# A change to a kernel

A Trainium2 kernel in raw Bass. Each change is traced through the code before it is run; then its result is given, and at the end why.

## The inputs

From the reference program:

~~~python
kernel_name = 'mk_adj_preln_d2_adj_r2_72ab54'
_drawn_inputs = setup_inputs
def setup_inputs(seed: int=0):
    np.random.seed(seed)
    _w = jnp.asarray
    def _rec_inputs():
        import jax
        import jax.numpy as jnp
        _gk = jax.random.key(seed)
        x = -0.0002928 + 1 * jax.random.normal(jax.random.fold_in(_gk, 1), (4096, 256), jnp.float32)
        _a = jax.random.bernoulli(jax.random.fold_in(_gk, 2), 0.00195312, (4096, 4096))
        adj = _a.astype(jnp.int32)
        return (x, adj)
    x, adj = _rec_inputs()
    def _L0_gnn_setup():
        import jax, jax.numpy as jnp
        import numpy as np
        N, D_IN, D_OUT = (4096, 256, 256)
        key = jax.random.key(seed)
        ks = jax.random.split(key, 8)
        scale_in = 1.0 / np.sqrt(D_IN)
        scale_cat = 1.0 / np.sqrt(2 * D_OUT)
        return {'x': jax.random.normal(ks[0], (N, D_IN), dtype=jnp.float32), 'adj': jax.random.randint(ks[1], (N, N), 0, 2, dtype=jnp.int32), 'W_self': jax.random.uniform(ks[2], (D_IN, D_OUT), jnp.float32, -scale_in, scale_in), 'b_self': jax.random.uniform(ks[3], (D_OUT,), jnp.float32, -scale_in, scale_in), 'W_nb': jax.random.uniform(ks[4], (D_IN, D_OUT), jnp.float32, -scale_in, scale_in), 'b_nb': jax.random.uniform(ks[5], (D_OUT,), jnp.float32, -scale_in, scale_in), 'W_comb': jax.random.uniform(ks[6], (2 * D_OUT, D_OUT), jnp.float32, -scale_cat, scale_cat), 'b_comb': jax.random.uniform(ks[7], (D_OUT,), jnp.float32, -scale_cat, scale_cat)}
    _L0_gnn_all = _L0_gnn_setup()
    _L0_gnn_in = {k: v for k, v in _L0_gnn_all.items() if k in ('W_self', 'b_self', 'W_nb', 'b_nb', 'W_comb', 'b_comb')}
    del _L0_gnn_all
    def _L1_gnn_setup():
        import jax, jax.numpy as jnp
        import numpy as np
        NEG_SLOPE = 0.2
        N, IN_DIM, OUT_DIM, N_HEADS = (2048, 256, 256, 4)
        D_K = OUT_DIM // N_HEADS
        key = jax.random.key(seed)
        k1, k2, k3, k4, k5 = jax.random.split(key, 5)
        H = jax.random.normal(k1, (N, IN_DIM), dtype=jnp.float32)
        A = jax.random.randint(k2, (N, N), 0, 2, dtype=jnp.int32)
        W = jax.random.normal(k3, (IN_DIM, OUT_DIM), dtype=jnp.float32) * (1.0 / np.sqrt(IN_DIM))
        a_l = jax.random.normal(k4, (N_HEADS, D_K), dtype=jnp.float32) * 0.1
        a_r = jax.random.normal(k5, (N_HEADS, D_K), dtype=jnp.float32) * 0.1
        return {'H': H, 'A': A, 'W': W, 'a_l': a_l, 'a_r': a_r}
    _L1_gnn_all = _L1_gnn_setup()
    _L1_gnn_in = {k: v for k, v in _L1_gnn_all.items() if k in ('W', 'a_l', 'a_r')}
    del _L1_gnn_all
    return {'x': x, 'adj': adj, 'L0_gnn_W_self': _L0_gnn_in['W_self'], 'L0_gnn_b_self': _L0_gnn_in['b_self'], 'L0_gnn_W_nb': _L0_gnn_in['W_nb'], 'L0_gnn_b_nb': _L0_gnn_in['b_nb'], 'L0_gnn_W_comb': _L0_gnn_in['W_comb'], 'L0_gnn_b_comb': _L0_gnn_in['b_comb'], 'L1_gnn_W': _L1_gnn_in['W'], 'L1_gnn_a_l': _L1_gnn_in['a_l'], 'L1_gnn_a_r': _L1_gnn_in['a_r']}
def setup_inputs(seed=0):
    import zlib
    import numpy as np
    out = dict(_drawn_inputs(seed))
    spreads = {}
    factors = {'L0_gnn_b_self': 5.646, 'L0_gnn_b_nb': 5.091, 'L0_gnn_b_comb': 3.1, 'L1_gnn_a_l': 3.606}
    for name, (base, spread) in spreads.items():
        noise = np.random.default_rng([zlib.crc32(name.encode()), seed]).standard_normal(out[name].shape)
        drawn = base * np.exp(spread * noise) if base else spread * noise
        out[name] = jnp.asarray(drawn.astype(out[name].dtype))
    for name, factor in factors.items():
        out[name] = (out[name] * factor).astype(out[name].dtype)
    return out
~~~

## The kernel

This version passes the check below. Parts that the changes do not touch are left out, as marked.

~~~python
from contextlib import ExitStack
import concourse.bass as bass
from concourse import mybir
F32 = mybir.dt.float32
F16 = mybir.dt.float16
BF16 = mybir.dt.bfloat16
F8 = mybir.dt.float8e4
I32 = mybir.dt.int32
I8 = mybir.dt.int8
U8 = mybir.dt.uint8
U16 = mybir.dt.uint16
ALU = mybir.AluOpType
ACT = mybir.ActivationFunctionType
AX_X = mybir.AxisListType.X
P = 128
N = 4096
D = 256
H = 4
DK = D // H
NK = N // (2 * P)
NT = 2 * NK
ONE = 0xB8
# ... lines 23 to 25 left out
GSCALE = 16.0
# ... lines 27 to 29 left out
DV = DK + 1
STRIP = 1024
NS = N // STRIP
NJ = STRIP // P
# ... lines 34 to 40 stand in the diff
PR = 4
def build(nc, x, adj, W_self, b_self, W_nb, b_nb, W_comb, b_comb, W, a_l, a_r, out):
    own_d = nc.dram_tensor("own_scratch", (NK, P, 2 * D), F32, kind="Internal").ap()
    x1_d = nc.dram_tensor("x1_scratch", (NT, P, D), F32, kind="Internal").ap()
    wh_d = nc.dram_tensor("wh_scratch", (NT, P, D), F32, kind="Internal").ap()
    s_d = nc.dram_tensor("s_scratch", (NG, STRIP), F32, kind="Internal").ap()
# ... lines 47 to 57 stand in the diff
    with ExitStack() as ctx:
        def sb(name, shape, dt):
            return ctx.enter_context(nc.sbuf_tensor(name, shape, dt))
        def psum(name, shape, dt):
            return ctx.enter_context(nc.psum_tensor(name, shape, dt))
        def sem(name):
            return ctx.enter_context(nc.semaphore(name))
        def early(k, at, n):
            return mask[:, k, N // 2 + 2 * at:N // 2 + 2 * (at + n)].bitcast(F32)
        mask = sb("mask", [P, NK, N], U16)
        mask32 = mask[:, :, :].bitcast(I32)
        sr = sb("sr", [P, NT, 3 * H], F32)
# ... lines 70 to 77 stand in the diff
        wc = early(2, 0, 4 * D).rearrange("p (c d) -> p c d", c=4)
# ... lines 79 to 84 left out
        diagf = early(5, 2 * D, 2 * P).rearrange("p (e n) -> p e n", e=2)
        bcol = early(5, 2 * D + 2 * P, 4)
        xin = early(6, 0, 4 * D).rearrange("p (b d) -> p b d", b=2)
# ... lines 88 to 95 left out
        shift = early(13, 64, 2)
# ... lines 97 to 108 stand in the diff
        h1T = late[:, 4 * D:6 * D].bitcast(F16).rearrange("p (e h d) -> p e h d", e=2, h=2)
        wh = late[:, 6 * D:8 * D].rearrange("p (e d) -> p e d", e=2)
        wext = late[:, 8 * D:8 * D + 2 * E1].bitcast(F16).rearrange("p (h c n) -> p h c n", h=2, c=2)
        stats1 = sb("stats1", [P, 6], F32)
        mv1 = sb("mv1", [P, 2], F32)
        std1 = sb("std1", [P, 1], F32)
        rstd1 = sb("rstd1", [P, 1], F32)
# ... lines 116 to 120 left out
        at = NT * 2 * VBLK
# ... lines 122 to 126 left out
        spare = g_flat[:, at:NT * 2 * D].bitcast(F32)
        def by_head(i):
# ... lines 129 to 138 stand in the diff
        total = late[:, 0:NJ * VBLK].rearrange("p (j n) -> p j n", j=NJ)
# ... lines 140 to 153 stand in the diff
        waits_passed = sem("waits_passed")
# ... lines 155 to 159 left out
        consts = sem("consts")
# ... lines 161 to 167 left out
        x_in = [sem(f"x_in{i}") for i in range(2)]
# ... lines 169 to 177 left out
        high_ready = sem("high_ready")
# ... lines 179 to 191 stand in the diff
        x1m_ready = sem("x1m_ready")
# ... lines 193 to 205 left out
        late_out = sem("late_out")
# ... lines 207 to 212 left out
        sT_ready = sem("sT_ready")
        s_row_ready = sem("s_row_ready")
        s_out = sem("s_out")
# ... lines 216 to 240 left out
        y_ready = sem("y_ready")
        stored = sem("stored")
        def wait_pair(eng, gr, q):
# ... lines 244 to 247 left out
            if q < NQ - 1:
# ... lines 249 to 262 stand in the diff
                                 ).then_inc(bias_in, 16)
            sp.dma_start(bcomb, b_comb.rearrange("(a d) -> a d", a=1).partition_broadcast(P)
                         .rearrange("p a d -> p (a d)")).then_inc(bias_in, 16)
            sp.dma_start(w_raw[:, :, 0:D], W.rearrange("(c p) d -> p c d", p=P)).then_inc(watt_in, 16)
# ... lines 267 to 296 stand in the diff
            for e in range(2):
                sp.wait_ge(wh_out[e], 16 * CH)
# ... lines 299 to 305 stand in the diff
            def load_s(gr):
                sp.dma_start(srow[gr % 2], s_d[gr:gr + 1, :].partition_broadcast(P)
                             .rearrange("p o n -> p (o n)")).then_inc(s_in[gr % 2], 16)
            def load_x1(gr):
                if gr:
                    sp.wait_ge(y_ready, gr)
                sp.dma_start(x1s[:, :, :], x1_v[gr % NS, gr // NS]).then_inc(x1_in, 16)
            def load_wh(h):
                sp.wait_ge(tmp_ready, 2 * PIECES.index((h, 0, 2 * CH)))
# ... lines 315 to 335 stand in the diff
            sp.wait_ge(wh_mm_ready, NT)
# ... lines 337 to 348 left out
            sp.wait_ge(stored, STORES * (NG + 1))
        @block.gpsimd
# ... lines 351 to 356 stand in the diff
            nc.gpsimd.affine_select(out=ident[:, :], in_=ident[:, :], compare_op=ALU.not_equal, fill=1.0,
                                    base=0, pattern=[[-1, P]], channel_multiplier=1).then_inc(consts, 1)
            for e in range(2):
                nc.gpsimd.affine_select(out=diagf[:, e, :], in_=diagf[:, e, :], compare_op=ALU.not_equal,
# ... lines 361 to 368 stand in the diff
                    pool.dma_start(own_d[bass.ds(i * 2 + b, 1)].rearrange("o p d -> p (o d)"),
# ... lines 370 to 387 stand in the diff
                               ).then_inc(x1_out[e], 16)
            def store_wh(t, e):
                pool.wait_ge(wh_ready, t + 1)
                pool.dma_start(wh_d[bass.ds(t, 1)].rearrange("o p d -> p (o d)"), wh[:, e, :]
# ... lines 392 to 415 stand in the diff
            store_wh(NT - 2, 0)
            pool.wait_ge(agg_ready, NT)
            nc.gpsimd.memset(whx[:, :, DK:DV], VSCALE).then_inc(ones_set, 1)
        @block.tensor
        def _(pe):
# ... lines 421 to 453 left out
            def products(k, b, e):
# ... lines 455 to 463 left out
                last.then_inc(mm_ready, 1)
# ... lines 465 to 467 left out
            with pe.Fori(0, NP2 - 1) as i:
                for b in range(2):
                    products(i * 2 + (b + 1), 1 - b, 0)
                    transposes(i * 2 + (b + 2), b)
# ... lines 472 to 502 stand in the diff
                if not isinstance(t, int) or t >= 1:
                    pe.wait_ge(h1T_copied, t)
                for c in range(2):
                    last = nc.tensor.transpose(ps_h[:, c * P:(c + 1) * P], h1[:, e, c * P:(c + 1) * P], ident[:, :])
                last.then_inc(h1T_ready, 1)
            def wh_product(t, e):
                pe.wait_ge(h1T_copied, t + 1)
                if not isinstance(t, int) or t >= 1:
                    pe.wait_ge(sr_ready, t)
                for c in range(2):
                    for hp, wp in ((0, 0), (0, 1), (1, 0)):
                        last = nc.tensor.matmul(ps_w[:, 0:E1], h1T[:, e, hp, c * P:(c + 1) * P],
# ... lines 515 to 539 stand in the diff
            nc.tensor.transpose(ps_r[0:H, 0:P], rmax[:, 1, :], ident[:, :]).then_inc(rT_ready, 1)
            pe.wait_ge(rtop_step, 2)
# ... lines 542 to 557 stand in the diff
                return last
            z32 = sgn.bitcast(I32)
            with pe.Fori(0, NG) as gr:
                for q in range(NQ):
                    pe.wait_ge(val_ready, gr // NS * NQ + (q + 1))
                    pe.wait_ge(z_ready, gr * NQ + (q + 1))
                    hold(pe, waits_passed)
                    for j in range(NJ):
                        if q == 0:
                            pe.wait_ge(plus_ready, gr * NJ + (j + 1))
                            hold(pe, waits_passed)
                        branch(q, j, 1, z32, ZR)
                    pe.wait_ge(pos_ready, gr * NQ + (q + 1))
                    hold(pe, waits_passed)
                    for j in range(NJ):
                        last = branch(q, j, 0, pos, PR)
                        if q == NQ - 1:
                            last.then_inc(pe_bank, 1)
                    if q < NQ - 1:
# ... lines 577 to 582 stand in the diff
                nc.scalar.activation(std, mv[:, :, 1], ACT.Sqrt, bias=eps[:, 0:1]).then_inc(std_ready, 1)
            def norm(k, b):
# ... lines 585 to 587 left out
                for e in range(2):
                    last = nc.scalar.activation(h[:, b, e * D:(e + 1) * D], xin[:, b, e * D:(e + 1) * D], ACT.Relu,
                                                bias=shift[:, e:e + 1], scale=rstd[:, e:e + 1])
                last.then_inc(h_ready, 1)
            def high_hT(k, b):
                act.wait_ge(hT_ready, k + 1)
                nc.scalar.activation(hT[0][:, b, :], ps_hT[b][:, :], ACT.Copy).then_inc(hT_high, 1)
# ... lines 595 to 601 stand in the diff
# ... lines 602 to 613 left out
            nc.scalar.activation(wext[:, 0, :, :], w_raw, ACT.Copy, scale=WSCALE).then_inc(ab_high, 1)
            with act.Fori(0, NP2 - 1) as i:
                for b in range(2):
# ... lines 617 to 619 left out
# ... lines 620 to 633 stand in the diff
                act.wait_ge(norm1_ready, t + 1)
                if not isinstance(t, int) or t >= 2:
# ... lines 636 to 638 left out
                nc.scalar.activation(x1[:, e, :], x1[:, e, :], ACT.Copy, bias=-1.0).then_inc(x1m_ready, 1)
            def high_h1T(t, e):
                act.wait_ge(h1T_ready, t + 1)
                nc.scalar.activation(h1T[:, e, 0, :], ps_h[:, 0:D], ACT.Copy).then_inc(h1T_high, 1)
            def copy_wh(t, e, k):
                act.wait_ge(wh_mm_ready, t + 1)
                if not isinstance(k, int) or k:
                    act.wait_ge(wh_out[e], k * 16)
# ... lines 647 to 667 stand in the diff
            with act.Fori(2, NK - 1) as k:
# ... lines 669 to 686 left out
            def read_minus(gr):
                for j in range(NJ):
                    act.wait_ge(pe_bank, gr * NJ + (j + 1))
# ... lines 690 to 695 left out
                    nc.scalar.activation(total[:, j, :], acc[j][:, VBLK:2 * VBLK], ACT.Copy,
# ... lines 697 to 702 stand in the diff
                nc.scalar.activation(ey[:, i * NJ // 2:(i + 1) * NJ // 2, :], y[:, i * NJ // 2:(i + 1) * NJ // 2, :],
# ... lines 704 to 717 left out
# ... lines 718 to 724 stand in the diff
# ... lines 725 to 731 left out
            for gr in range(1, NG):
                for q in range(NQ):
# ... lines 734 to 745 left out
                    if q == (7 if gr % NS == 0 else 5):
                        exps(gr - 1)
# ... lines 748 to 759 stand in the diff
                dve.wait_ge(dve_step, k * 2 + 1)
                if not isinstance(k, int) or k:
                    dve.wait_ge(h_ready, k)
                hold(dve, waits_passed)
                for e in range(2):
                    last = nc.vector.bn_aggr(mv[:, e, :], stats[:, e, :])
                last.then_inc(var_ready, 1)
# ... lines 767 to 776 left out
            def outputs(k, b, i):
                if not isinstance(i, int) or i:
                    dve.wait_ge(own_out[b], i * 16)
                for e in range(2):
                    bank = ps_mm[2 * b + e]
# ... lines 782 to 790 stand in the diff
# ... lines 791 to 793 left out
            nc.vector.tensor_copy(bwide, bcol.unsqueeze(2).to_broadcast([P, 4, P])).then_inc(bwide_ready, 1)
# ... lines 795 to 820 left out
            nc.vector.scalar_tensor_tensor(wext[:, 1, :, :], w_raw, WSCALE, wext[:, 0, :, :],
                                           ALU.mult, ALU.subtract).then_inc(ab_ready, 1)
            dve.wait_ge(ab_ready, 4)
            def two_pairs(i):
                for b in range(2):
                    variances(i * 2 + (b + 2), b, i + 1)
                    low_hT(i * 2 + (b + 1), 1 - b)
# ... lines 828 to 879 stand in the diff
                dve.wait_ge(h1T_high, t + 1)
# ... lines 881 to 911 stand in the diff
                if gr == NG:
# ... lines 913 to 931 left out
            def pos_of(gr, q):
# ... lines 933 to 940 stand in the diff
# ... lines 941 to 973 left out
            def sums(gr):
                dve.wait_ge(plus_ready, (gr + 2) * NJ)
                nc.vector.tensor_tensor(total[:, :, 0:DV], total[:, :, 0:DV], total[:, :, DV:VBLK], ALU.add
                                        ).then_inc(num_ready, 1)
            def denominators(gr):
                dve.wait_ge(num_ready, gr + 1)
                nc.vector.tensor_scalar(den[:, 0, :], total[:, :, DK], 1e-30, None, ALU.max).then_inc(den_step, 1)
                dve.wait_ge(den_step, gr * 2 + 1)
                nc.vector.reciprocal(den[:, 1, :], den[:, 0, :]).then_inc(den_step, 1)
# ... lines 983 to 989 stand in the diff
                                        den[:, 1, :].unsqueeze(2).to_broadcast([P, NJ, DK]), ALU.mult
# ... lines 991 to 996 left out
            def finish(gr):
                dve.wait_ge(add_step, gr + 1)
# ... lines 999 to 1012 stand in the diff
            nc.vector.tensor_reduce(rmax[:, 0, :], sr[:, 0:NT - 1, H:2 * H].rearrange("p t h -> p h t"), AX_X, ALU.max
# ... lines 1014 to 1129 left out
def hold(eng, waits_passed):
    eng.sem_inc(waits_passed, 1)
def dve_has(k, b):
    return b == 1 and k % 2 == 1
ASIGN = sum(not dve_has(k, b) for k in range(NK) for b in range(2))
# ... lines 1135 to 1140 stand in the diff
        "L0_gnn_b_comb", "L1_gnn_W", "L1_gnn_a_l", "L1_gnn_a_r"]
# ... lines 1142 to 1156 left out
~~~

## The check

Each version is built for the chip and then run in the instruction-level simulator with its race detector on. The run must end, and the outputs must be finite and agree with the reference within bounds. A version can fail by a data race, a semaphore race, a deadlock, NaN or inf, wrong values, a read of memory that it has not written, or a refusal by the build. The simulator fills memory that was never written with NaN and refuses most reads of bytes that still belong to an earlier tile. The race detector takes semaphore waits and drains, with what follows from them, as order. Queue order serves between TensorE's matmuls and transposes, except in the row-tile case below; on another engine it does not order a compute instruction's write after an earlier compute instruction's read, whatever the distance. It also counts as data races, when nothing orders them, two engines on one PSUM bank and 32-partition quadrant, reads included; two matmuls from different row tiles of one tiling mode into one bank and quadrant; and two Pool instructions in which different Q7 cores both read or both write the same 16 partitions, the cores being counted from each operand's start partition. A wait on an engine's compute instruction covers its earlier compute instructions. Most reads of SBUF or PSUM bytes last written under another tensor's name are refused, padding included.

## Change 1, to the kernel above

~~~diff
--- before.py
+++ after.py
@@ -34,7 +34,11 @@
 NG = H * NS
 VBLK = 2 * DV
 CH = 4
-STORES = 32
+UN = 4
+UP = P // UN
+STORES = 32 * UN
+GD = 2 * D + 2
+TURN = 11
 NCH = NK // CH
 NQ = NK // 2
 ZR = 8
@@ -47,11 +51,10 @@
     s0_d = nc.dram_tensor("s0_scratch", (1, STRIP), F32, kind="Internal").ap()
     x1_v = x1_d.rearrange("(s j) p (h d) -> s h p j d", j=NJ, h=H)
     wh_v = wh_d.rearrange("t p (h d) -> h p t d", h=H)
-    out_v = out.rearrange("(s k p e) (h d) -> s h e p k d", s=NS, p=P, e=2, h=H)
-    x_v = x.rearrange("(k p e) d -> k p (e d)", p=P, e=2)
-    adj_v = adj.rearrange("(k p e) m -> k p (e m)", p=P, e=2)
+    out_v = out.rearrange("(a s k i e) (h d) -> s h a e i k d", a=UN, s=NS, i=UP, e=2, h=H)
+    x_v = x.rearrange("(a k i e) d -> a k i (e d)", a=UN, i=UP, e=2)
+    adj_v = adj.rearrange("(f k j e) (a c) -> k f a j e c", f=UN, j=UP, e=2, a=UN)
     HALF = N // 2
-    HK = NK // 2
     NP2 = NK // 2
     E1 = D + 3 * H
     WS = STRIP // 2
@@ -70,8 +73,7 @@
         diag = sb("diag", [P, 2 * P], U16)
         ident = sb("ident", [P, P], F32)
         ones = sb("ones", [P, 1], F32)
-        g = sb("g", [P, NT, 2 * D], F16)
-        identb = sb("identb", [P, P], BF16)
+        g = sb("g", [P, NT, GD], F16)
         eps = sb("eps", [P, 1], F32)
         w_in = [early(i, 0, 2 * D).rearrange("p (c d) -> p c d", c=2) for i in (0, 1)]
         wT = [early(i, 2 * D, 2 * D).rearrange("p (q d) -> p q d", q=2) for i in (0, 1)]
@@ -97,12 +99,12 @@
         stage = sb("stage", [P, 2, HALF], I32)
         bits = sb("bits", [P, 2, HALF], U8)
         junk = sb("junk", [P, HALF], U8)
-        degp = sb("degp", [P, NT, 2], F32)
-        mT = sb("mT", [P, 2, N // 2], BF16)
+        stage2 = sb("stage2", [P, HALF], I32)
+        halves = [stage[:, 0, :], stage[:, 1, :], stage2[:, :]]
         rows = sb("rows", [P, 4, D], F32)
         own = rows[:, 0:2, :]
         xt = rows[:, 2:4, :]
-        deg = sb("deg", [P, 3], F32)
+        deg = sb("deg", [P, 2], F32)
         late = sb("late", [P, 4 * 2 * D + 2 * E1], F32)
         x1 = late[:, 0:2 * D].rearrange("p (e d) -> p e d", e=2)
         h1 = late[:, 2 * D:4 * D].rearrange("p (e d) -> p e d", e=2)
@@ -129,10 +131,9 @@
             return spare[:, i * H * NT:(i + 1) * H * NT].rearrange("p (h t) -> p h t", h=H)
         dr, y_c, bound = (by_head(i) for i in range(3))
         ex = spare[:, 3 * H * NT:5 * H * NT].rearrange("p (i h t) -> p i h t", i=2, h=H)
-        s_row = spare[:, 5 * H * NT:6 * H * NT]
-        s_c = by_head(6)
+        s_c = by_head(5)
         sgn = stage[:, :, :].rearrange("p f m -> p (f m)").bitcast(I8).rearrange("p (k n) -> p k n", k=ZR)
-        pos = mT[:, :, :].rearrange("p e m -> p (e m)").bitcast(I32).rearrange("p (k n) -> p k n", k=PR)
+        pos = stage2[:, :].rearrange("p (k n) -> p k n", k=PR)
         fac = junk[:, :].bitcast(F32).rearrange("p (i h t) -> p i h t", i=4, h=H)
         srow = [bits[:, :, :].rearrange("p f m -> p (f m)").bitcast(F32),
                 rows[:, :, :].rearrange("p e d -> p (e d)")]
@@ -140,14 +141,14 @@
         x1s = late[:, NJ * VBLK:NJ * (VBLK + DK)].rearrange("p (j n) -> p j n", j=NJ)
         y = late[:, NJ * (VBLK + DK):NJ * (VBLK + 2 * DK)].rearrange("p (j n) -> p j n", j=NJ)
         ey = late[:, NJ * (VBLK + 2 * DK):NJ * (VBLK + 3 * DK)].rearrange("p (j n) -> p j n", j=NJ)
+        s_row = late[0:H * NK, NJ * (VBLK + 2 * DK):NJ * (VBLK + 2 * DK) + 2 * P]
         ps_t32 = [psum(f"ps_t{i}", [P, 2 * D], F32)[:, :] for i in range(2)]
         ps_a = [psum(f"ps_a{i}", [P, 2 * D], F32) for i in range(2)]
         ps_x = [psum(f"ps_x{i}", [P, 2 * D], F32) for i in range(2)]
         ps_h = psum("ps_h", [P, 2 * D], F32)
         ps_w = psum("ps_w", [P, 2 * D], F32)
-        ps_t = [t.bitcast(BF16) for t in ps_t32]
         acc = ps_x + ps_t32 + ps_a + [ps_h, ps_w]
-        ps_s = ps_x[0][:, 0:P]
+        ps_s = ps_x[0][0:H * NK, 0:2 * P]
         ps_r = ps_x[1]
         ps_mm = ps_x + ps_a
         ps_hT = [ps_h, ps_w]
@@ -179,13 +180,10 @@
         own_ready = sem("own_ready")
         mm_free = sem("mm_free")
         own_out = [sem(f"own_out{i}") for i in range(2)]
-        stage_in = [sem(f"stage_in{i}") for i in range(2)]
+        stage_in = [sem(f"stage_in{i}") for i in range(3)]
         row_in = [sem(f"row_in{i}") for i in range(2)]
         bits_ready = sem("bits_ready")
-        deg_ready = sem("deg_ready")
-        words_ready = sem("words_ready")
-        words_copied = sem("words_copied")
-        kept = sem("kept")
+        turned = sem("turned")
         agg_ready = sem("agg_ready")
         post_step = sem("post_step")
         x1_ready = sem("x1_ready")
@@ -249,14 +247,17 @@
                 eng.wait_ge(pe_pair, gr * (NQ - 1) + q + 1)
             else:
                 eng.wait_ge(pe_bank, (gr + 1) * NJ)
+        def last_rows(eng, i, a):
+            for e in range(2):
+                eng.dma_start(out_v[NS - 1, H - 1, a, e, :, i * 2:i * 2 + 2],
+                              y[a * UP:(a + 1) * UP, i * NJ // 2:(i + 1) * NJ // 2, :]
+                              .rearrange("p (k e) d -> p e k d", e=2)[:, e]).then_inc(stored, 16)
         block = ctx.enter_context(nc.Block())
         @block.sync
         def _(sp):
-            sp.dma_start(xin[:, 0, :], x_v[0]).then_inc(x_in[0], 16)
             for i, w in enumerate((W_self, W_nb)):
                 sp.dma_start(w_in[i], w.rearrange("(c p) d -> p c d", p=P)).then_inc(wpair_in, 16)
             sp.dma_start(wc, W_comb.rearrange("(c p) d -> p c d", p=P)).then_inc(wc_in, 16)
-            sp.dma_start(xin[:, 1, :], x_v[1]).then_inc(x_in[1], 16)
             with nc.allow_non_contiguous_dma(reason="bias vectors as columns, 256 elements each"):
                 for i, b in enumerate((b_self, b_nb)):
                     sp.dma_start(bcol[:, 2 * i:2 * i + 2], b.rearrange("(c p) -> p c", p=P)
@@ -267,30 +268,30 @@
             for i, a in enumerate((a_l, a_r)):
                 sp.dma_start(abc[:, i, :], a.rearrange("(o h) d -> o (h d)", o=1).partition_broadcast(P)
                              .rearrange("p a d -> p (a d)")).then_inc(watt_in, 16)
-            def adj_rows(k, e):
-                for f in range(2):
-                    if not (isinstance(k, int) and k == 0 and e == 0):
-                        sp.wait_ge(bits_ready, (k * 2 + e) * 2 - 1 + f)
-                    sp.dma_start(stage[:, f, :],
-                                 adj_v[bass.ds(k, 1), :, e * N + f * HALF:e * N + (f + 1) * HALF]
-                                 .rearrange("o p m -> p (o m)")).then_inc(stage_in[f], 16)
-            adj_rows(0, 0)
+            def adj_rows(n):
+                if n >= 3:
+                    sp.wait_ge(bits_ready, n - 2)
+                for a in range(UN):
+                    sp.dma_start(halves[n % 3][a * UP:(a + 1) * UP, :].rearrange("p (e c) -> p e c", e=2),
+                                 adj_v[n // UN, n % UN, a]).then_inc(stage_in[n % 3], 16)
+            for n in range(3):
+                adj_rows(n)
             with sp.Fori(0, NP2 - 1) as i:
                 for b in range(2):
                     sp.wait_ge(h_ready, i * 2 + b + 1)
-                    sp.dma_start(xin[:, b, :], x_v[bass.ds(i * 2 + (b + 2), 1)].rearrange("o p d -> p (o d)")
-                                 ).then_inc(x_in[b], 16)
-            adj_rows(0, 1)
-            with sp.Fori(1, NK) as k:
-                for e in range(2):
-                    adj_rows(k, e)
+                    for a in range(UN):
+                        sp.dma_start(xin[a * UP:(a + 1) * UP, b, :],
+                                     x_v[a, bass.ds(i * 2 + (b + 2), 1)].rearrange("o i d -> (o i) d")
+                                     ).then_inc(x_in[b], 16)
+            for n in range(3, 2 * NT):
+                adj_rows(n)
             sp.wait_ge(sr_ready, NJ)
             with nc.allow_non_contiguous_dma("s is turned from a column into a row"):
-                sp.dma_start(s0_d.rearrange("o (j p) -> p (o j)", p=P),
-                             sr[:, 0:NJ, 0:1].rearrange("p j o -> p (j o)")).then_inc(late_out, 16)
-            sp.wait_ge(late_out, 16)
-            sp.wait_ge(words_ready, NT * 2)
-            sp.wait_ge(deg_ready, NT * 2)
+                for e in range(2):
+                    sp.dma_start(s0_d.rearrange("o (j p e) -> e p (o j)", p=P, e=2)[e],
+                                 sr[:, 0:NJ, 0:1].rearrange("p (j e) o -> p e (j o)", e=2)[:, e]).then_inc(late_out, 16)
+            sp.wait_ge(late_out, 32)
+            sp.wait_ge(turned, NT * 2)
             sp.dma_start(srow[0], s0_d[0:1, :].partition_broadcast(P).rearrange("p o n -> p (o n)")
                          ).then_inc(s_in[0], 16)
             sp.wait_ge(agg_ready, NT)
@@ -299,7 +300,7 @@
             sp.dma_start(whx[:, 0:2 * CH, 0:DK], wh_v[0, :, 0:2 * CH, :]).then_inc(wh_first[0], 16)
             sp.wait_ge(wh_ready, NT)
             sp.dma_start(wh_d[NT - 1], wh[:, 1, :]).then_inc(late_out, 16)
-            sp.wait_ge(late_out, 32)
+            sp.wait_ge(late_out, 48)
             for e in range(2):
                 sp.wait_ge(wh_out[e], 16 * (NK - e))
             sp.dma_start(whx[:, 2 * CH:NT, 0:DK], wh_v[0, :, 2 * CH:NT, :]).then_inc(wh_first[1], 16)
@@ -315,21 +316,21 @@
                 sp.dma_start(whx[:, :, 0:DK], wh_v[h]).then_inc(wh_in, 16)
             def store(gr):
                 sp.wait_ge(y_ready, gr + 1)
-                for e in range(2):
-                    sp.dma_start(out_v[gr % NS, gr // NS, e],
-                                 y[:, :, :].rearrange("p (k e) d -> p e k d", e=2)[:, e]).then_inc(stored, 16)
+                for a in range(UN):
+                    for e in range(2):
+                        sp.dma_start(out_v[gr % NS, gr // NS, a, e],
+                                     y[a * UP:(a + 1) * UP, :, :].rearrange("p (k e) d -> p e k d", e=2)[:, e]
+                                     ).then_inc(stored, 16)
             def store_half(i):
                 sp.wait_ge(y_ready, NG + i)
-                for e in range(2):
-                    sp.dma_start(out_v[NS - 1, H - 1, e, :, i * 2:i * 2 + 2],
-                                 y[:, i * NJ // 2:(i + 1) * NJ // 2, :].rearrange("p (k e) d -> p e k d", e=2)[:, e]
-                                 ).then_inc(stored, 16)
+                for a in range(UN // 2):
+                    last_rows(sp, i, a)
             def next_s(gr):
                 sp.wait_ge(act_signs, gr * ASIGN)
                 sp.wait_ge(dve_signs, gr * DSIGN)
                 load_s(gr + 1)
             sp.wait_ge(s_row_ready, 1)
-            sp.dma_start(s_d.rearrange("g (j p) -> (g j) p", p=P), s_row).then_inc(s_out, 16)
+            sp.dma_start(s_d.rearrange("g (j n) -> (g j) n", n=2 * P), s_row).then_inc(s_out, 16)
             sp.wait_ge(s_out, 16)
             sp.wait_ge(x1_ready, NT)
             load_s(1)
@@ -351,6 +352,7 @@
         def _(pool):
             nc.gpsimd.memset(ident[:, :], 0.0).then_inc(zeroed, 1)
             nc.gpsimd.memset(diagf, 0.0).then_inc(zeroed, 1)
+            nc.gpsimd.memset(g[:, :, 2 * D:2 * D + 1], 1.0)
             nc.gpsimd.memset(ones[:, :], 1.0)
             nc.gpsimd.memset(eps[:, :], EPS).then_inc(consts, 1)
             pool.wait_ge(zeroed, 2)
@@ -361,8 +363,7 @@
                                         fill=float(ONE << (8 * e)), base=0, pattern=[[-1, P]],
                                         channel_multiplier=1).then_inc(consts, 1)
             pool.wait_ge(consts, 4)
-            nc.gpsimd.tensor_copy(identb[:, :], ident[:, :]).then_inc(consts, 1)
-            nc.gpsimd.tensor_copy(diag[:, :], diagf.rearrange("p e n -> p (e n)")).then_inc(consts, 1)
+            nc.gpsimd.tensor_copy(diag[:, :].rearrange("p (n e) -> p e n", e=2), diagf).then_inc(consts, 1)
             with pool.Fori(0, NP2) as i:
                 for b in range(2):
                     pool.wait_ge(own_ready, (i * 2 + b) * 2 + 2)
@@ -370,18 +371,13 @@
                                    ownA[:, b, :]).then_inc(own_out[b], 16)
             for b in range(2):
                 pool.wait_ge(own_out[b], 16 * NP2)
-            def keep(k, e):
-                for f in range(2):
-                    pool.wait_ge(words_copied, (k * 2 + e) * 2 + (f + 1))
-                    hold(pool, waits_passed)
-                    nc.gpsimd.tensor_copy(
-                        mask32[:, f * HK:(f + 1) * HK, bass.ds((k * 2 + e) * (P // 2), P // 2)],
-                        mT[:, e, f * HK * P:(f + 1) * HK * P].bitcast(I32).rearrange("p (k n) -> p k n", k=HK)
-                    ).then_inc(kept, 1)
             def row(k, e):
-                for dst, src in ((xt, x_v), (own, own_d)):
-                    pool.dma_start(dst[:, e, :], src[bass.ds(k, 1), :, e * D:(e + 1) * D]
-                                   .rearrange("o p d -> p (o d)")).then_inc(row_in[e], 16)
+                for a in range(UN):
+                    pool.dma_start(xt[a * UP:(a + 1) * UP, e, :],
+                                   x_v[a, bass.ds(k, 1), :, e * D:(e + 1) * D].rearrange("o i d -> (o i) d")
+                                   ).then_inc(row_in[e], 16)
+                pool.dma_start(own[:, e, :], own_d[bass.ds(k, 1), :, e * D:(e + 1) * D]
+                               .rearrange("o p d -> p (o d)")).then_inc(row_in[e], 16)
             def store_x1(k, e):
                 pool.wait_ge(x1m_ready, k * 2 + (e + 1))
                 pool.dma_start(x1_d[bass.ds(k * 2 + e, 1)].rearrange("o p d -> p (o d)"), x1[:, e, :]
@@ -392,24 +388,18 @@
                                ).then_inc(wh_out[e], 16)
             row(0, 0)
             row(0, 1)
-            keep(0, 0)
-            keep(0, 1)
             store_x1(0, 0)
             row(1, 0)
             with pool.Fori(1, NK - 1) as k:
-                keep(k, 0)
                 store_x1(k - 1, 1)
                 row(k, 1)
                 store_wh(k * 2 - 2, 0)
-                keep(k, 1)
                 store_x1(k, 0)
                 row(k + 1, 0)
                 store_wh(k * 2 - 1, 1)
-            keep(NK - 1, 0)
             store_x1(NK - 2, 1)
             row(NK - 1, 1)
             store_wh(NT - 4, 0)
-            keep(NK - 1, 1)
             store_x1(NK - 1, 0)
             store_wh(NT - 3, 1)
             store_x1(NK - 1, 1)
@@ -472,31 +462,22 @@
                     products(i * 2 + (b + 1), 1 - b, 1)
             products(NK - 1, 1, 0)
             products(NK - 1, 1, 1)
-            def words(t, e):
-                for f in range(2):
-                    pe.wait_ge(bits_ready, t * 2 + (f + 1))
-                    if not isinstance(t, int) or t >= 1:
-                        pe.wait_ge(words_copied, t * 2 + (f - 1))
-                    w = bits[:, f, :].bitcast(BF16)
-                    for q in range(HK):
-                        last = nc.tensor.transpose(ps_t[f][:, q * P:(q + 1) * P], w[:, q * P:(q + 1) * P],
-                                                   identb[:, :])
-                    last.then_inc(words_ready, 1)
-            def sums(t, e, f):
-                if f == 0:
-                    pe.wait_ge(words_copied, t * 2 + 2)
-                    if not isinstance(t, int) or t >= 2:
+            def sums(t, e, first, end):
+                if first == 0:
+                    pe.wait_ge(turned, (t // 2 + 1) * UN)
+                    if t >= 2:
                         pe.wait_ge(x1_ready, t - 1)
                     hold(pe, waits_passed)
-                m = mT[:, e, :].bitcast(F8).rearrange("p (k n b) -> p k b n", k=NK, b=2)
-                for kk in range(f * HK, (f + 1) * HK):
+                for kk in range(first, end):
+                    if t == 0:
+                        pe.wait_ge(mm_free, 2 * kk + 6)
                     for b in range(2):
-                        for part in range(2):
-                            last = nc.tensor.matmul(ps_a[e][:, 0:D], m[:, kk, b, :],
-                                                    g[:, 2 * kk + b, part * D:(part + 1) * D],
-                                                    start=(kk == 0 and b + part == 0),
-                                                    stop=(kk == NK - 1 and b + part == 2))
-                if f == 1:
+                        at = bytes_of(mask32[:, kk, t // 2 * P:(t // 2 + 1) * P], e, b)
+                        nc.tensor.matmul(ps_t32[e][:, 0:D + 1], at, g[:, 2 * kk + b, D:2 * D + 1],
+                                         start=kk + b == 0, stop=kk == NK - 1 and b == 1, skip_group_check=True)
+                        last = nc.tensor.matmul(ps_t32[e][:, 0:D], at, g[:, 2 * kk + b, 0:D], start=False,
+                                                stop=kk == NK - 1 and b == 1, skip_group_check=True)
+                if end == NK:
                     last.then_inc(agg_ready, 1)
             def turn_h1(t, e):
                 pe.wait_ge(h1_ready, t + 1)
@@ -515,25 +496,13 @@
                                                 wext[:, wp, c, :], start=(c == 0 and hp + wp == 0),
                                                 stop=(c == 1 and hp == 1))
                 last.then_inc(wh_mm_ready, 1)
-            def tile(t, e, first=False, final=False):
-                sums(t, e, 0)
-                if not final:
-                    words(t + 1, 1 - e)
-                if not first:
-                    turn_h1(t - 1, 1 - e)
-                sums(t, e, 1)
-                if not first:
-                    wh_product(t - 1, 1 - e)
-            pe.wait_ge(consts, 6)
-            words(0, 0)
-            pe.wait_ge(mm_free, 2 * NK + 4)
-            tile(0, 0, first=True)
-            tile(1, 1)
-            with pe.Fori(1, NK - 1) as k:
-                for e in range(2):
-                    tile(k * 2 + e, e)
-            tile(NT - 2, 0)
-            tile(NT - 1, 1, final=True)
+            for t in range(NT):
+                sums(t, t % 2, 0, TURN)
+                if t:
+                    turn_h1(t - 1, 1 - t % 2)
+                sums(t, t % 2, TURN, NK)
+                if t:
+                    wh_product(t - 1, 1 - t % 2)
             turn_h1(NT - 1, 1)
             wh_product(NT - 1, 1)
             pe.wait_ge(rmax_ready, 1)
@@ -542,16 +511,17 @@
             nc.tensor.matmul(ps_r[:, P:P + H], ones[0:H, 0:1].to_broadcast([H, P]), rtop[:, 1:1 + H],
                              start=True, stop=True).then_inc(rall_ready, 1)
             pe.wait_ge(s_compact, 1)
-            nc.tensor.transpose(ps_s, s_c.rearrange("p h t -> p (h t)"), ident[:, :]).then_inc(sT_ready, 1)
+            for e in range(2):
+                last = nc.tensor.transpose(ps_s[:, e * P:(e + 1) * P],
+                                           s_c.rearrange("p h (k e) -> p e (h k)", e=2)[:, e, :], ident[:, :])
+            last.then_inc(sT_ready, 1)
             pe.wait_ge(s_row_ready, 1)
-            def bytes_of(t):
-                return t.bitcast(F8).rearrange("p (n b) -> p b n", b=2)
             def branch(q, j, br, ring, size):
                 for k in (2 * q, 2 * q + 1):
                     for b in range(2):
                         last = nc.tensor.matmul(
                             acc[j][:, br * VBLK:(br + 1) * VBLK],
-                            bytes_of(ring[:, k % size, j * (P // 2):(j + 1) * (P // 2)])[:, b, :],
+                            bytes_of(ring[:, k % size, j // 2 * P:(j // 2 + 1) * P], j % 2, b),
                             val[:, 2 * k + b, br * VBLK:(br + 1) * VBLK],
                             start=br == 1 and k == 0 and b == 0, stop=k == NK - 1 and b == 1,
                             skip_group_check=True)
@@ -577,6 +547,9 @@
                         last.then_inc(pe_pair, 1)
         @block.scalar
         def _(act):
+            for b in range(2):
+                for a in range(UN):
+                    act.dma_start(xin[a * UP:(a + 1) * UP, b, :], x_v[a, b]).then_inc(x_in[b], 16)
             act.wait_ge(consts, 4)
             def stds(k):
                 act.wait_ge(var_ready, k + 1)
@@ -595,7 +568,7 @@
             def highs(k, b):
                 for e in range(2):
                     act.wait_ge(mm_ready, k * 2 + (e + 1))
-                    nc.scalar.activation(g[:, bass.ds(k * 2 + e, 1), 0:D], ps_mm[2 * b + e][:, D:2 * D].unsqueeze(1),
+                    nc.scalar.activation(g[:, bass.ds(k * 2 + e, 1), D:2 * D], ps_mm[2 * b + e][:, D:2 * D].unsqueeze(1),
                                          ACT.Copy, scale=GSCALE / WSCALE).then_inc(high_ready, 1)
             stds(0)
             norm(0, 0)
@@ -620,14 +593,6 @@
                     high_hT(i * 2 + (b + 2), b)
             highs(NK - 2, 0)
             highs(NK - 1, 1)
-            def degrees(t):
-                for f in range(2):
-                    if not isinstance(t, int) or t or f:
-                        act.wait_ge(deg_ready, t * 2 + f)
-                    act.wait_ge(bits_ready, t * 2 + (f + 1))
-                    nc.scalar.activation(junk[:, :], bits[:, f, :], ACT.Copy,
-                                         accum_out=degp[:, bass.ds(t, 1), f:f + 1].rearrange("p o f -> p (o f)")
-                                         ).then_inc(deg_ready, 1)
             def norm1(t, e):
                 act.wait_ge(var1_ready, t + 1)
                 nc.scalar.activation(std1[:, :], mv1[:, 1:2], ACT.Sqrt, bias=eps[:, 0:1]).then_inc(std1_ready, 1)
@@ -647,21 +612,15 @@
                 nc.scalar.activation(wh[:, e, :], ps_w[:, 0:D], ACT.Copy, scale=VSCALE / WSCALE).then_inc(wh_ready, 1)
                 nc.scalar.activation(sr[:, bass.ds(t, 1), :], ps_w[:, D:E1].unsqueeze(1), ACT.Copy,
                                      scale=1.0 / WSCALE).then_inc(sr_ready, 1)
-            degrees(0)
-            degrees(1)
-            degrees(2)
             norm1(0, 0)
             high_h1T(0, 0)
-            degrees(3)
             copy_wh(0, 0, 0)
             norm1(1, 1)
             def two_tiles(k):
                 high_h1T(k * 2 - 1, 1)
-                degrees(k * 2 + 2)
                 copy_wh(k * 2 - 1, 1, k - 1)
                 norm1(k * 2, 0)
                 high_h1T(k * 2, 0)
-                degrees(k * 2 + 3)
                 copy_wh(k * 2, 0, k)
                 norm1(k * 2 + 1, 1)
             two_tiles(1)
@@ -697,6 +656,8 @@
                                          scale=fac_col(fac, 3, gr, j)).then_inc(minus_ready, 1)
             def exps(gr):
                 act.wait_ge(div_ready, gr + 1)
+                if gr == 0:
+                    act.wait_ge(s_out, 16)
                 nc.scalar.activation(ey[:, :, :], y[:, :, :], ACT.Exp).then_inc(exp_ready, 1)
             def last_exps(i):
                 act.wait_ge(div_ready, NG + i)
@@ -718,7 +679,8 @@
             nc.scalar.activation(fac[:, 1, :, :], dr, ACT.Exp, scale=SLOPE).then_inc(fac_ready, 1)
             value_highs(0)
             act.wait_ge(sT_ready, 1)
-            nc.scalar.activation(s_row, ps_s, ACT.Copy).then_inc(s_row_ready, 1)
+            nc.scalar.activation(s_row.rearrange("q (n e) -> q e n", e=2), ps_s.rearrange("q (e n) -> q e n", e=2), ACT.Copy
+                                 ).then_inc(s_row_ready, 1)
             value_highs(1)
             signs(0, 2)
             act.wait_ge(expo_ready, 1)
@@ -748,12 +710,16 @@
             read_minus(NG - 1)
             last_exps(0)
             last_exps(1)
+            for i in range(2):
+                act.wait_ge(y_ready, NG + i)
+                for a in range(UN // 2, UN):
+                    last_rows(act, i, a)
         @block.vector
         def _(dve):
             dve.sem_inc(hT_copied, 2)
             dve.sem_inc(mm_free, 4)
             def variances(k, b, i):
-                dve.wait_ge(x_in[b], (i + 1) * 16)
+                dve.wait_ge(x_in[b], (i + 1) * 16 * UN)
                 for e in range(2):
                     last = nc.vector.bn_stats(stats[:, e, :], xin[:, b, e * D:(e + 1) * D])
                 last.then_inc(dve_step, 1)
@@ -782,9 +748,9 @@
                     dve.wait_ge(high_ready, k * 2 + (e + 1))
                     nc.vector.scalar_tensor_tensor(ownA[:, b, e * D:(e + 1) * D], bank[:, 0:D], 1.0 / WSCALE,
                                                    cbias, ALU.mult, ALU.add).then_inc(own_ready, 1)
-                    nc.vector.scalar_tensor_tensor(g[:, bass.ds(k * 2 + e, 1), D:2 * D].rearrange("p o d -> p (o d)"),
+                    nc.vector.scalar_tensor_tensor(g[:, bass.ds(k * 2 + e, 1), 0:D].rearrange("p o d -> p (o d)"),
                                                    bank[:, D:2 * D], GSCALE / WSCALE,
-                                                   g[:, bass.ds(k * 2 + e, 1), 0:D].rearrange("p o d -> p (o d)"),
+                                                   g[:, bass.ds(k * 2 + e, 1), D:2 * D].rearrange("p o d -> p (o d)"),
                                                    ALU.mult, ALU.subtract).then_inc(mm_free, 1)
             variances(0, 0, 0)
             factors(0)
@@ -828,52 +794,46 @@
                     factors(i * 2 + (b + 2))
                     outputs(i * 2 + b, b, i)
             two_pairs(0)
-            with dve.Fori(1, NP2 - 1) as i:
+            with dve.Fori(1, NP2 - 2) as i:
                 two_pairs(i)
-            def to_bits(t):
-                for f in range(2):
-                    dve.wait_ge(stage_in[f], (t + 1) * 16)
-                    if not (isinstance(t, int) and t == 0):
-                        dve.wait_ge(words_ready, t * 2 + (f - 1))
-                        dve.wait_ge(deg_ready, t * 2 + (f - 1))
-                    nc.vector.tensor_scalar(bits[:, f, :], stage[:, f, :], 0.0, float(ONE), ALU.is_gt, ALU.mult
-                                            ).then_inc(bits_ready, 1)
-            def copy_words(t, e):
-                for f in range(2):
-                    dve.wait_ge(words_ready, t * 2 + (f + 1))
-                    if not isinstance(t, int) or t >= 2:
-                        if f == 0:
-                            dve.wait_ge(agg_ready, t - 1)
-                        dve.wait_ge(kept, t * 2 + (f - 3))
-                    nc.vector.tensor_copy(mT[:, e, f * HK * P:(f + 1) * HK * P], ps_t[f][:, :]
-                                          ).then_inc(words_copied, 1)
-            def post(t, e, k):
-                STEPS = 6
+            def to_bits(n):
+                dve.wait_ge(stage_in[n % 3], (n // 3 + 1) * 16 * UN)
+                if n >= 2:
+                    dve.wait_ge(turned, n - 1)
+                nc.vector.tensor_scalar(bits[:, n % 2, :].rearrange("p (m e s) -> p e m s", e=2, s=2),
+                                        halves[n % 3].rearrange("p (e m s) -> p e m s", e=2, s=2),
+                                        0.0, float(ONE), ALU.is_gt, ALU.mult).then_inc(bits_ready, 1)
+            def turn(n):
+                dve.wait_ge(bits_ready, n + 1)
+                nc.vector.transpose(mask32[:, :, n * UP:(n + 1) * UP],
+                                    bits[:, n % 2, :].bitcast(I32).rearrange("p (k i) -> p k i", k=NK)).then_inc(turned, 1)
+            def post(t, between):
+                STEPS = 5
+                e, k = t % 2, t // 2
                 def link(ins, n):
                     ins.then_inc(post_step, 1)
                     dve.wait_ge(post_step, t * STEPS + n)
-                dve.wait_ge(deg_ready, t * 2 + 2)
-                link(nc.vector.tensor_reduce(deg[:, 0:1], degp[:, bass.ds(t, 1), :], AX_X, ALU.add), 1)
-                link(nc.vector.tensor_scalar(deg[:, 1:2], deg[:, 0:1], float(ONE), -GSCALE / ONE, ALU.max, ALU.mult), 2)
-                link(nc.vector.reciprocal(deg[:, 2:3], deg[:, 1:2]), 3)
                 dve.wait_ge(agg_ready, t + 1)
-                dve.wait_ge(row_in[e], (k + 1) * 32)
-                if not isinstance(t, int) or t >= 2:
+                link(nc.vector.tensor_scalar(deg[:, 0:1], ps_t32[e][:, D:D + 1], -1.0, GSCALE, ALU.min, ALU.mult), 1)
+                link(nc.vector.reciprocal(deg[:, 1:2], deg[:, 0:1]), 2)
+                dve.wait_ge(row_in[e], (k + 1) * 16 * (UN + 1))
+                if t >= 2:
                     dve.wait_ge(x1_out[e], k * 16)
                     dve.wait_ge(h1_ready, t - 1)
                     hold(dve, waits_passed)
-                link(nc.vector.scalar_tensor_tensor(x1[:, e, :], ps_a[e][:, 0:D], deg[:, 2:3], own[:, e, :],
-                                                    ALU.mult, ALU.add), 4)
+                link(nc.vector.scalar_tensor_tensor(x1[:, e, :], ps_t32[e][:, 0:D], deg[:, 1:2], own[:, e, :],
+                                                    ALU.mult, ALU.add), 3)
                 nc.vector.scalar_tensor_tensor(x1[:, e, :], x1[:, e, :], 0.0, xt[:, e, :], ALU.max, ALU.add
                                                ).then_inc(x1_ready, 1)
                 dve.wait_ge(x1_ready, t + 1)
-                link(nc.vector.bn_stats(stats1[:, :], x1[:, e, :]), 5)
-                if not isinstance(t, int) or t >= 1:
+                link(nc.vector.bn_stats(stats1[:, :], x1[:, e, :]), 4)
+                if t >= 1:
                     dve.wait_ge(h1_ready, t)
                 hold(dve, waits_passed)
                 nc.vector.bn_aggr(mv1[:, :], stats1[:, :]).then_inc(var1_ready, 1)
+                between()
                 dve.wait_ge(std1_ready, t + 1)
-                link(nc.vector.reciprocal(rstd1[:, :], std1[:, :]), 6)
+                link(nc.vector.reciprocal(rstd1[:, :], std1[:, :]), 5)
                 nc.vector.scalar_tensor_tensor(shift1[:, :], mv1[:, 0:1], -1.0, rstd1[:, :], ALU.mult, ALU.mult
                                                ).then_inc(norm1_ready, 1)
             def low_h1T(t, e):
@@ -881,31 +841,34 @@
                 nc.vector.tensor_tensor(h1T[:, e, 1, :], ps_h[:, 0:D], h1T[:, e, 0, :], ALU.subtract
                                         ).then_inc(h1T_copied, 1)
             def set_self_edges(k):
-                dve.wait_ge(kept, k * 4 + 4)
-                hold(dve, waits_passed)
-                blk = mask32[:, bass.ds(k, 1), bass.ds(k * P, P)].rearrange("p o n -> p (o n)")
+                dve.wait_ge(consts, 5)
+                dve.wait_ge(agg_ready, 2 * k + 2)
+                blk = mask32[:, k, k * P:(k + 1) * P]
                 nc.vector.tensor_tensor(blk, blk, diag[:, :].bitcast(I32), ALU.bitwise_or).then_inc(self_edges, 1)
+            to_bits(0)
+            turn(0)
+            two_pairs(NP2 - 2)
             low_hT(NK - 1, 1)
-            to_bits(0)
+            for n in range(1, UN):
+                to_bits(n)
+                turn(n)
             outputs(NK - 2, 0, NP2 - 1)
             outputs(NK - 1, 1, NP2 - 1)
-            copy_words(0, 0)
-            to_bits(1)
-            copy_words(1, 1)
-            to_bits(2)
-            post(0, 0, 0)
-            copy_words(2, 0)
-            low_h1T(0, 0)
-            to_bits(3)
-            post(1, 1, 0)
-            with dve.Fori(1, NK - 1) as k:
-                for e in range(2):
-                    copy_words(k * 2 + (e + 1), 1 - e)
-                    low_h1T(k * 2 + (e - 1), 1 - e)
-                    to_bits(k * 2 + (e + 2))
-                    if e == 0:
-                        set_self_edges(k - 1)
-                    post(k * 2 + e, e, k)
+            for n in range(UN, UN + 2):
+                to_bits(n)
+                turn(n)
+            for t in range(NT - 2):
+                n = 2 * t + UN + 2
+                more = n < 2 * NT
+                post(t, lambda: to_bits(n) if more else None)
+                if more:
+                    turn(n)
+                    to_bits(n + 1)
+                low_h1T(t, t % 2)
+                if more:
+                    turn(n + 1)
+                if t % 2 == 0 and t:
+                    set_self_edges(t // 2 - 1)
             def signs(gr, q):
                 if q == NQ:
                     gr, q = gr + 1, 0
@@ -933,8 +896,7 @@
                 dve.wait_ge(z_ready, gr * NQ + q + 1)
                 wait_pair(dve, gr, q - PR // 2)
                 if gr == 0 and q < 2:
-                    dve.wait_ge(agg_ready, NT - 1 + q)
-                    dve.wait_ge(kept, 2 * (NT - 1 + q))
+                    dve.wait_ge(bits_ready, 2 * NT)
                 nc.vector.tensor_scalar(pos[:, 2 * q % PR:2 * q % PR + 2, :],
                                         sgn[:, 2 * q % ZR:2 * q % ZR + 2, :].bitcast(I32), 1, TWO_BITS,
                                         ALU.logical_shift_right, ALU.bitwise_and).then_inc(pos_ready, 1)
@@ -983,7 +945,7 @@
             def divide(gr):
                 dve.wait_ge(den_step, gr * 2 + 2)
                 if gr:
-                    dve.wait_ge(stored, gr * 32)
+                    dve.wait_ge(stored, gr * STORES)
                 else:
                     dve.wait_ge(x1_in, 16)
                 nc.vector.tensor_tensor(y[:, :, :], total[:, :, 0:DK],
@@ -999,14 +961,11 @@
                 nc.vector.scalar_tensor_tensor(y[:, :, :], y[:, :, :], 0.0, ey[:, :, :], ALU.max, ALU.add
                                                ).then_inc(y_ready, 1)
             dve.sem_inc(plus_ready, NJ)
-            copy_words(NT - 1, 1)
-            low_h1T(NT - 3, 1)
-            set_self_edges(NK - 2)
-            post(NT - 2, 0, NK - 1)
+            post(NT - 2, lambda: set_self_edges(NK - 2))
             low_h1T(NT - 2, 0)
             signs(0, 0)
             signs(0, 1)
-            post(NT - 1, 1, NK - 1)
+            post(NT - 1, lambda: None)
             z_of(0, 0)
             low_h1T(NT - 1, 1)
             dve.wait_ge(sr_ready, NT - 1)
@@ -1135,6 +1094,8 @@
 DSIGN = NT - ASIGN
 def sign_bytes(sgn, k, b):
     return sgn[:, k % ZR, :].rearrange("p (n b) -> p b n", b=2)[:, b, :]
+def bytes_of(words, e, b):
+    return words.bitcast(F8).rearrange("p (n e b) -> p e b n", e=2, b=2)[:, e, b, :]
 def fac_col(fac, i, gr, j):
     return fac[:, i, :, :].rearrange("p h t -> p (h t)")[:, gr * NJ + j:gr * NJ + j + 1]
 _INS = ["x", "adj", "L0_gnn_W_self", "L0_gnn_b_self", "L0_gnn_W_nb", "L0_gnn_b_nb", "L0_gnn_W_comb",
~~~

### Trace

1. The hunks in order.
- Constants: `UN`=4, `UP`=32, `STORES`=128, `GD`=514, `TURN`=11.
- `x_v`, `adj_v`, `out_v`: node order becomes (a, k, i, e), partition a*32+i.
- Tensors: `g` widened, `identb`, `degp` and `mT` dropped, `stage2` added, `deg` 2 wide.
- `s_row` moves to `late`, `s_c` to head slot 5, `pos` to `stage2`, `ps_s` to 64 x 256.
- Semaphores: `turned` replaces words/kept/deg; `stage_in` gets 3.
- SP: four DMAs per x tile and adjacency piece, two for s0, eight per store.
- Pool: ones column in `g`, `diag` interleaved, `keep` gone, five DMAs per `row`.
- PE: no word transposes; `sums` in `ps_t32` with a degree column; new `bytes_of`.
- ACT: first x loads, `degrees` gone, `g` halves swapped, half the final stores.
- DVE: `to_bits`, `turn`, `post`, self edges, unrolled tile loop.

2. Space. `mT` (2*2048*2 = 8192 B) goes and `stage2` (2048*4 = 8192 B) comes. `g` grows by 32*2*2 = 128 B, while `identb` and `degp` release 512 B. The total falls.

3. Does the mask land where `g` expects it? For n=4k+f, `adj_v[n // UN, n % UN, a]` gives rows f*1024+k*64+j*2+e and columns a*1024+c on partition a*32+j, shape [32,2,1024] on both sides. `to_bits` puts column (m,s) of row parity e at byte m*4+e*2+s. As int32, word m = k'*32+i. The 32x32 vector transpose sends it to partition a*32+i, `mask32[.., k', n*32+j]`. The source node is a*1024+k'*64+i*2+s, which `x_v` puts on partition a*32+i, tile 2k'+s. The destination word is k*128+f*32+j, partition f*32+j of tile pair k. `bytes_of` picks (e,b) in the same order. The geometry agrees. The Trainium skill ("VectorE: DVE Perf Modes") calls this transpose independent 32x32 blocks in SBUF, which is just what is used. Whether the builder takes int32 in 3-D form, it does not say.

4. Stage slots. n=0,1,2 fill slots 0,1,2. n=3 waits `bits_ready` 1, so `to_bits(0)` has read slot 0. Each piece adds 4*16=64, and `to_bits(3)` waits 128 on slot 0. The second group is issued only after the first wait has passed, so the counts cannot mix. n=63 uses slot 0 with 22*64. Bits slots: `to_bits(2)` waits `turned` 1, the read by `turn(0)`. `turn(n)` waits `bits_ready` n+1 before reading.

5. Can `turn` destroy the early weights and xin? They live in words 1024 and up. `turn(0)` touches words 0..31 only. Word 1024 is first written at n=32, in tile loop t=13 (2*13+6). DVE has then passed `agg_ready` 14, hence all PE products, and `std1_ready` and `row_in`; the latter follow ACT's early work and Pool's waits on all `own_out`. Ordered.

6. Startup. DVE runs i=0..5, then `to_bits(0)`, `turn(0)`, then i=6. SP's loop i=6 needs `h_ready` 14, made from the factors of tile 13 in i=5. `adj_rows(3)` comes after that loop and `to_bits(3)` after i=6, so nothing circles. x waits: ACT's four DMAs give 64, and `variances` waits 64*(i+1). Good.

7. PE `sums(0)` waits `turned` 4; DVE issues turns 1..3 before `outputs(14)`. For kk it waits `mm_free` 2kk+6: initial 4 plus two per `outputs`, so kk=0 needs 6 and kk=15 needs 36, the total. ACT's high half is covered, since DVE waited `high_ready` before incrementing. The matmul operand D:2D+1 is 257 columns, written by ACT and, for column 2D, by Pool's memset. That memset has no increment, but the eps memset behind it increments `consts`. The removed `pe.wait_ge(consts, 6)` leaves the question of whether PE waits at all: its early identity-transpose setup is left out. It uses `ident`, whose writes are later than this memset, so any correct wait for it covers the column.

8. Accumulation. The first matmul starts the bank and sets columns 0..256; the low one uses start False on 0..255 and adds. No other group opens in `ps_t32[e]`, while `ps_h` is another bank. 0xB8 is -1 in float8e4, so column D holds -degree. min(-1)*16 then reciprocal gives -1/(16*deg), cancelling the sign and GSCALE. Reuse: `sums(2)` waits `x1_ready` 1, after both reads of tile 0.

9. The tile loop, by count. `sums(2m)` needs `turned` 4m+4. Before `low_h1T(2m-1)`, which depends on PE entering `sums(2m)`, DVE has done 2(2m-1)+7 = 4m+5 turns. At t=28 n=62 and 63 finish, so `sums(30)` gets 64. ACT `copy_wh(0)` needs `wh_product(0)`, needing `low_h1T(0)` in trip 0; `post(1)` then gets std1. No cycle. `post_step` has five increments per tile, matching STEPS.

10. Same-engine hazards in `post`. `deg`, `x1` and `stats1` steps are linked or waited; `mv1` rewriting waits `h1_ready` t, and `stats1` rewriting follows the std1 wait, so `bn_aggr` had finished.

11. Self edges. `set_self_edges(k)` waits `agg_ready` 2k+2, and PE's own `turned` 4k+4 wait lies behind it, so turns are complete. `consts` totals 1+1+2+1 = 5, matching the wait. `diag` half e at word n holds ONE<<(8e), byte (e,e): correct. The call for k=15 is in left-out lines.

12. Pool rows: 5*16=80 per row; `post` waits (k+1)*80. `row(1,0)` follows `store_x1(0,0)`, whose x1m implies the reads of tile 0 are done.

13. s path. s0: index j*256+p*2+e, two DMAs, `late_out` 32, then 48. `s_c` with (k e) split gives [128,64] transposes into 64 x 128 halves; ACT interleaves to n*2+e. Sign bytes at 4n+2e+b match. `s_row` takes `late` columns 2064..2319, over `wext`, whose last PE read precedes `sT_ready`, and under `ey`; `exps(0)` waits `s_out` 16. `srow[0]` overlays `bits` after `turned` 64. `pos` overlays `stage2` after `bits_ready` 64. `sgn` writes follow `turn(63)`, which waited that too.

14. Stores. Eight DMAs give 128 per group; `divide` waits gr*128. The last group gives 128 per half (SP a=0,1, ACT a=2,3), so 15*128+256 = 17*128, the final wait. `out_v` [i,k,d] matches the y slices. The divide for the last halves is left out; whether it counts with `STORES` cannot be read.

15. Weighing. No fault is certain or shown possible in the printed lines. The riskiest new access is the DVE transpose into `mask32`, read by PE; `pe.wait_ge(turned, (t // 2 + 1) * UN)` closes it. Residual doubt lies in the builder's view of the int32 transpose and in unseen waits. The forecast is a pass.

Verdict before the run: it passes the check (chance of passing: 77 in 100).

### Result

The version passed the check. It also gave the right result on a Trainium2 chip.

## Why change 1 passed

A near version failed with a semaphore race:

~~~text
SemaphoreRace: DVE (I-7034) waits for semaphore $194 stored >= 32, which can be met by SP (I-464) (incremented it to 16), SP (I-465) (incremented it to 32) and also by SP (I-470) (incremented it to 112), SP (I-471) (incremented it to 128): on hardware the wait may pass after either.
~~~

From that version to this one:

~~~diff
--- before.py
+++ after.py
@@ -946,5 +946,5 @@
                 dve.wait_ge(den_step, gr * 2 + 2)
                 if gr:
-                    dve.wait_ge(stored, gr * 32)
+                    dve.wait_ge(stored, gr * STORES)
                 else:
                     dve.wait_ge(x1_in, 16)
~~~

The easiest place to break is the reuse of `y`. `store(gr)` now issues UN*2 = 8 DMAs, each with `.then_inc(stored, 16)`, so a group adds 8*16 = 128, which is `STORES = 32 * UN`. `divide` overwrites all of `y` behind `dve.wait_ge(stored, gr * STORES)`: 128 at gr = 1, reached only when all eight DMAs have completed.

The near version kept `gr * 32`, the count for the old two DMAs. Its message shows SP's increments to 16 and 32, and others to 112 and 128, as all able to meet `stored >= 32`: any two completed DMAs of the group suffice. The wait is that of gr = 1, since 1*32 = 32 and the one line changed between the two versions is this wait. DVE could then rewrite `y` while the other stores still read it; the run names only the semaphore race.

The rule is the check's: for DMA increments such as these, one that a wait does not count must be ordered after the wait or after the increments that it counts. The DMA page of the Trainium skill agrees, warning that DMAs in flight on one semaphore can fill each other's count. A wait for the full sum of everything issued leaves no such choice. In the version before this change two DMAs gave 2*16 = 32, so the literal was the full sum there.

The trace in hindsight. The forecast was right. Step 14 decided it: eight DMAs give 128 and "`divide` waits gr*128". Step 15 put the riskiest place at the mask transpose instead, which the `turned` wait closes. One detail of step 7 is false: not all writes of `ident` are later than the memset of `g`, since Pool zeroes `ident` first; only its last write, the `affine_select`, is later, and that is enough for the step's conclusion. The result settles the builder's acceptance of the int32 `nc.vector.transpose` in 3-D form, left open in steps 3 and 15. Step 7 rested on PE's left-out early wait, step 11 on the left-out call for k = 15, and step 14 left open the divide of the last halves; the pass shows that these hold as a whole, without showing their lines.

To carry over. When a transfer is split into more DMAs on one semaphore, recount every wait on it, above all the wait that frees the source buffer, and check that each asks for the full sum of the DMAs it must cover, with any other increment ordered after the wait or after theirs.
